# LSTM residual kernel: the gate accumulator split into two PSUM banks per step with a completion semaphore for each half, the x staging group shortened from four steps to two, and the PE loop body shortened to four steps

A Trainium2 kernel in raw Bass, reviewed for correctness before it was run.

## The reference

~~~python
import numpy as np
import jax
import jax.numpy as jnp
def _softmax(x, axis=-1):
    return jax.nn.softmax(x, axis=axis)
def _gelu(x):
    return jax.nn.gelu(x, approximate=True)
def _silu(x):
    return jax.nn.silu(x)
def _sigmoid(x):
    return jax.nn.sigmoid(x)
def _layernorm(x, axis=-1, eps=1e-05):
    m = jnp.mean(x, axis=axis, keepdims=True)
    v = jnp.var(x, axis=axis, keepdims=True)
    return (x - m) / jnp.sqrt(v + eps)
def _scatter_add(tgt, idx, src, axis=0):
    return tgt.at[idx].add(src)
def _segment_sum(src, seg, n):
    return jax.ops.segment_sum(src, seg, n)
kernel_name = 'mk_cond_resid_d1_seqx_r2_45fdf4'
def setup_inputs(seed: int=0):
    np.random.seed(seed)
    _w = jnp.asarray
    def _rec_inputs():
        import jax
        import jax.numpy as jnp
        _rk = jax.random.key(seed)
        x = -0.000125 + 0.9999 * jax.random.normal(jax.random.fold_in(_rk, 1), (32, 512, 512), jnp.float32)
        _lenS = 512 - jax.random.randint(jax.random.fold_in(_rk, 7), (32,), 0, max(1, 512 // 4) + 1, jnp.int32)
        _lenS2 = 512 - jax.random.randint(jax.random.fold_in(_rk, 8), (32,), 0, max(1, 512 // 4) + 1, jnp.int32)
        cond_1024 = -0.00493535 + 1.00056 * jax.random.normal(jax.random.fold_in(_rk, 11), (32, 512), jnp.float32)
        return (x, cond_1024)
    x, cond_1024 = _rec_inputs()
    def _L0_cond_setup():
        import jax, jax.numpy as jnp
        import numpy as np
        import math
        N, T, D, H = (64, 256, 512, 512)
        key = jax.random.key(seed)
        k1, k2, k3, k4 = jax.random.split(key, 4)
        x = jax.random.normal(k1, (N, T, D), dtype=jnp.float32)
        h0 = jax.random.normal(k2, (N, H), dtype=jnp.float32)
        Wx = jax.random.normal(k3, (D, 4 * H), dtype=jnp.float32) / math.sqrt(D)
        Wh = jax.random.normal(k4, (H, 4 * H), dtype=jnp.float32) / math.sqrt(H)
        b = jnp.zeros((4 * H,), dtype=jnp.float32)
        return {'x': x, 'h0': h0, 'Wx': Wx, 'Wh': Wh, 'b': b}
    _L0_cond_all = _L0_cond_setup()
    _L0_cond_in = {k: v for k, v in _L0_cond_all.items() if k in ('Wx', 'Wh', 'b')}
    del _L0_cond_all
    return {'x': x, 'cond_1024': cond_1024, 'L0_cond_Wx': _L0_cond_in['Wx'], 'L0_cond_Wh': _L0_cond_in['Wh'], 'L0_cond_b': _L0_cond_in['b']}
def reference(x, cond_1024, L0_cond_Wx, L0_cond_Wh, L0_cond_b):
    import jax
    import jax.numpy as jnp
    def _L0_cond_ref(x, h0, Wx, Wh, b):
        import jax, jax.numpy as jnp
        import numpy as np
        import math
        N, T, D, H = (64, 256, 512, 512)
        Hdim = h0.shape[1]
        c0 = jnp.zeros_like(h0)
        xW = jnp.einsum('ntd,dk->tnk', x, Wx) + b
        def step(carry, xw_t):
            prev_h, prev_c = carry
            a = xw_t + prev_h @ Wh
            i = jax.nn.sigmoid(a[:, :Hdim])
            f = jax.nn.sigmoid(a[:, Hdim:2 * Hdim])
            o = jax.nn.sigmoid(a[:, 2 * Hdim:3 * Hdim])
            g = jnp.tanh(a[:, 3 * Hdim:])
            next_c = f * prev_c + i * g
            next_h = o * jnp.tanh(next_c)
            return ((next_h, next_c), next_h)
        _, hs = jax.lax.scan(step, (h0, c0), xW)
        return jnp.transpose(hs, (1, 0, 2))
    x = x + _L0_cond_ref(x, cond_1024, L0_cond_Wx, L0_cond_Wh, L0_cond_b)
    return x
_drawn_inputs = setup_inputs
def setup_inputs(seed=0):
    import zlib
    import numpy as np
    out = dict(_drawn_inputs(seed))
    spreads = {'L0_cond_b': (0.0, 0.1)}
    factors = {}
    for name, (base, spread) in spreads.items():
        noise = np.random.default_rng([zlib.crc32(name.encode()), seed]).standard_normal(out[name].shape)
        drawn = base * np.exp(spread * noise) if base else spread * noise
        out[name] = jnp.asarray(drawn.astype(out[name].dtype))
    for name, factor in factors.items():
        out[name] = (out[name] * factor).astype(out[name].dtype)
    return out
~~~

## The kernel before

This version passed the check below.

~~~python
from contextlib import ExitStack
import concourse.bass as bass
from concourse import mybir
ALU = mybir.AluOpType
ACT = mybir.ActivationFunctionType
F32 = mybir.dt.float32
F16 = mybir.dt.float16
P = 128
GATES = 4
WSCALE = 64.0
CHUNK = 8
GROUP = 4
SLOTS = 4
def lstm_residual(nc, x, h0, w_x, w_h, bias, out):
    N, T, D = x.shape
    H = h0.shape[1]
    J = D // P
    assert D == H and J * N == P and w_x.shape[1] == GATES * H
    G = GATES * P
    RING = CHUNK * SLOTS
    CHUNKS = T // CHUNK
    assert T % CHUNK == 0 and CHUNK == 2 * GROUP and CHUNKS > SLOTS
    X_DMA = 16 * J
    UNSCALE = 1.0 / WSCALE
    x_v = [x[:, :, j * P:(j + 1) * P] for j in range(J)]
    out_v = [out[:, :, j * P:(j + 1) * P] for j in range(J)]
    w_v = [[w[j * P + k * N:j * P + (k + 1) * N, :] for j in range(J)] for w in (w_x, w_h) for k in range(J)]
    with ExitStack() as ctx:
        def sb(name, shape, dt):
            return ctx.enter_context(nc.sbuf_tensor(name, shape, dt))
        def psum(name, shape, dt):
            return ctx.enter_context(nc.psum_tensor(name, shape, dt))
        def sem(name):
            return ctx.enter_context(nc.semaphore(name))
        w_hi = sb("w_hi", [P, 2, J, J, G], F16)
        w_lo = sb("w_lo", [P, 2, J, J, G], F16)
        w_raw = sb("w_raw", [P, 2 * J, GATES * H], F32)
        bias_raw = sb("bias_raw", [P, G], F32)
        zeros = sb("zeros", [P, G], F16)
        x_ring = sb("x_ring", [P, RING * P], F32)
        h0_raw = sb("h0_raw", [P, P], F32)
        x_hi = sb("x_hi", [P, GROUP * P], F16)
        x_lo = sb("x_lo", [P, GROUP * P], F16)
        xT = sb("xT", [P, 2, 2, GROUP, P], F16)
        h_hi = sb("h_hi", [P, P], F16)
        h_lo = sb("h_lo", [P, P], F16)
        h_full = sb("h_full", [P, GROUP, P], F32)
        hT_hi = sb("hT_hi", [P, P], F16)
        hT_lo = sb("hT_lo", [P, P], F16)
        i_f = sb("i_f", [P, 2 * P], F32)
        g_gate = sb("g_gate", [P, P], F32)
        o_gate = sb("o_gate", [P, P], F32)
        c_state = sb("c_state", [P, P], F32)
        i_g = sb("i_g", [P, P], F32)
        f_c = sb("f_c", [P, P], F32)
        tanh_c = sb("tanh_c", [P, P], F32)
        gates = [psum(f"gates{p}", [P, G], F32) for p in range(2)]
        w_loaded = [sem(f"w_loaded{n}") for n in range(2 * J)]
        bias_loaded = sem("bias_loaded")
        h0_loaded = sem("h0_loaded")
        x_loaded = sem("x_loaded")
        out_stored = sem("out_stored")
        w_hi_ready = sem("w_hi_ready")
        w_lo_ready = sem("w_lo_ready")
        zeros_ready = sem("zeros_ready")
        banks_open = sem("banks_open")
        c_zeroed = sem("c_zeroed")
        x_hi_ready = sem("x_hi_ready")
        x_lo_ready = sem("x_lo_ready")
        xT_ready = sem("xT_ready")
        seeded = sem("seeded")
        gates_ready = sem("gates_ready")
        if_ready = sem("if_ready")
        g_ready = sem("g_ready")
        o_ready = sem("o_ready")
        i_g_ready = sem("i_g_ready")
        c_ready = sem("c_ready")
        tanh_c_ready = sem("tanh_c_ready")
        h_hi_ready = sem("h_hi_ready")
        h_full_ready = sem("h_full_ready")
        h_lo_ready = sem("h_lo_ready")
        hT_hi_ready = sem("hT_hi_ready")
        hT_lo_ready = sem("hT_lo_ready")
        out_ready = sem("out_ready")
        block = ctx.enter_context(nc.Block())
        def steps(engine, step):
            with nc.Fori(0, CHUNKS - 1, engines=(engine,), hint_back_edge=True) as c:
                for s in range(CHUNK):
                    step(c, s, CHUNK)
            for s in range(CHUNK):
                step(CHUNKS - 1, s, CHUNK - 1 - s)
        def ring_of(group):
            return bass.ds(group % (RING // GROUP) * (GROUP * P), GROUP * P)
        @block.sync
        def _(sp):
            def in_ring(j, slot, first=0, count=CHUNK):
                rows = x_ring[j * N:(j + 1) * N, bass.ds(slot * (CHUNK * P) + first * P, count * P)]
                return rows.rearrange("n (t f) -> n t f", f=P)
            def load_x(slot, t0):
                for j in range(J):
                    sp.dma_start(in_ring(j, slot), x_v[j][:, bass.ds(t0, CHUNK), :]).then_inc(x_loaded, 16)
            def store(slot, t0, first=0, count=CHUNK):
                for j in range(J):
                    sp.dma_start(out_v[j][:, bass.ds(t0 + first, count), :],
                                 in_ring(j, slot, first, count)).then_inc(out_stored, 16)
            def load_w(n):
                for j in (0, 2, 1, 3):
                    sp.dma_start(w_raw[j * N:(j + 1) * N, n, :], w_v[n][j]).then_inc(w_loaded[n], 16)
            def chunk(c, loads=True):
                slot, t_out, t_in = c % SLOTS, c * CHUNK, (c + SLOTS) * CHUNK
                if not isinstance(c, int):
                    slot, t_out, t_in = sp.snap(slot), sp.snap(t_out), sp.snap(t_in)
                sp.wait_ge(out_ready, c * CHUNK + CHUNK)
                store(slot, t_out)
                if loads:
                    sp.wait_ge(x_loaded, (c + SLOTS) * X_DMA)
                    sp.wait_ge(out_stored, c * X_DMA + X_DMA)
                    load_x(slot, t_in)
            load_x(0, 0)
            for n in range(J):
                load_w(n)
            for j in range(J):
                src = bias.rearrange("(o g f) -> o g f", o=1, g=GATES)[:, :, j * P:(j + 1) * P]
                sp.dma_start(bias_raw[j * N:(j + 1) * N, :].rearrange("p (g f) -> p g f", g=GATES),
                             src.broadcast_to([N, GATES, P])).then_inc(bias_loaded, 16)
            for n in range(J, 2 * J):
                load_w(n)
            for c in range(1, SLOTS):
                sp.wait_ge(x_loaded, c * X_DMA)
                load_x(c, c * CHUNK)
            with sp.Fori(0, CHUNKS - SLOTS) as c:
                chunk(c)
            for c in range(CHUNKS - SLOTS, CHUNKS - 1):
                chunk(c, loads=False)
            for first in range(0, CHUNK, GROUP):
                sp.wait_ge(out_ready, T - CHUNK + first + GROUP)
                store((CHUNKS - 1) % SLOTS, T - CHUNK, first, GROUP)
            sp.wait_ge(out_stored, (CHUNKS + 1) * X_DMA)
        @block.tensor
        def _(pe):
            def add(bank, stationary, w, which, k):
                for j in range(J):
                    mm = nc.tensor.matmul(gates[bank][j * N:(j + 1) * N, :], stationary, w[:, which, k, j, :],
                                          start=False, stop=False, skip_group_check=True)
                return mm
            def project(t, s, waits=False):
                slot, r = (s // GROUP) % 2, s % GROUP
                for part, w in ((0, w_hi), (0, w_lo), (1, w_hi)):
                    for k in range(J):
                        if waits and w is w_hi and not part:
                            pe.wait_ge(w_hi_ready, k + 1)
                        if waits and w is w_lo:
                            pe.wait_ge(w_lo_ready, k + 1)
                        add(s % 2, xT[:, slot, part, r, k * N:(k + 1) * N], w, 0, k)
            def recur(t, s):
                now = t + 1 if isinstance(t, int) else pe.snap(t + 1)
                pe.wait_ge(hT_hi_ready, now)
                for w in (w_hi, w_lo):
                    for k in range(J):
                        add(s % 2, hT_hi[:, k * N:(k + 1) * N], w, 1, k)
                pe.wait_ge(hT_lo_ready, now)
                for k in range(J):
                    mm = add(s % 2, hT_lo[:, k * N:(k + 1) * N], w_hi, 1, k)
                mm.then_inc(gates_ready, 1)
            def step(c, s, left):
                t = c * CHUNK + s
                recur(t, s)
                if left:
                    if (s + 1) % GROUP == 0:
                        pe.wait_ge(xT_ready, t + (1 + GROUP))
                    pe.wait_ge(seeded, t + 2)
                    project(t + 1, (s + 1) % CHUNK)
            pe.wait_ge(zeros_ready, 1)
            for p in range(2):
                mm = nc.tensor.matmul(gates[p][:, :], zeros[:, 0:P], zeros[:, :], start=True, stop=True)
            mm.then_inc(banks_open, 1)
            pe.wait_ge(seeded, 1)
            pe.wait_ge(xT_ready, GROUP)
            project(0, 0, waits=True)
            for k in range(J):
                pe.wait_ge(w_lo_ready, J + k + 1)
            steps(mybir.EngineType.PE, step)
        @block.scalar
        def _(act):
            def seed(t, s):
                nc.scalar.activation(gates[s % 2][:, :], bias_raw[:, :], ACT.Copy, scale=WSCALE).then_inc(seeded, 1)
            def cast_x(group):
                nc.scalar.activation(x_hi[:, :], x_ring[:, ring_of(group)], ACT.Copy).then_inc(x_hi_ready, GROUP)
            def step(c, s, left):
                t = c * CHUNK + s
                act.wait_ge(gates_ready, t + 1)
                bank = gates[s % 2]
                nc.scalar.activation(i_f[:, :], bank[:, 0:2 * P], ACT.Sigmoid,
                                     scale=UNSCALE).then_inc(if_ready, 1)
                nc.scalar.activation(g_gate[:, :], bank[:, 3 * P:4 * P], ACT.Tanh,
                                     scale=UNSCALE).then_inc(g_ready, 1)
                nc.scalar.activation(o_gate[:, :], bank[:, 2 * P:3 * P], ACT.Sigmoid,
                                     scale=UNSCALE).then_inc(o_ready, 1)
                act.wait_ge(c_ready, t + 1)
                nc.scalar.activation(tanh_c[:, :], c_state[:, :], ACT.Tanh).then_inc(tanh_c_ready, 1)
                if left >= 2:
                    act.wait_ge(o_ready, t + 1)
                    seed(t + 2, s + 2)
                if s % GROUP == 0 and left >= GROUP:
                    if (s + GROUP) % CHUNK == 0:
                        act.wait_ge(x_loaded, (t + (GROUP + CHUNK)) * (X_DMA // CHUNK))
                    cast_x(c * 2 + (s // GROUP + 1))
            def split_hi(n):
                act.wait_ge(w_loaded[n], 16 * J)
                src = w_raw[:, n, :].rearrange("p (g j f) -> p j g f", g=GATES, j=J)
                dst = w_hi[:, n // J, n % J, :, :].rearrange("p j (g f) -> p j g f", g=GATES)
                for j in range(J):
                    a = nc.scalar.activation(dst[:, j, :, :], src[:, j, :, :], ACT.Copy, scale=WSCALE)
                a.then_inc(w_hi_ready, 1)
            act.dma_start(h0_raw[:, :], h0.rearrange("n (j f) -> j n f", j=J)).then_inc(h0_loaded, 16)
            act.preload_act_table_set("sigmoid_and_others")
            act.wait_ge(x_loaded, X_DMA)
            cast_x(0)
            for n in range(J):
                split_hi(n)
            act.wait_ge(bias_loaded, 16 * J)
            act.wait_ge(banks_open, 1)
            seed(0, 0)
            seed(1, 1)
            for n in range(J, 2 * J):
                split_hi(n)
            steps(mybir.EngineType.Activation, step)
        @block.vector
        def _(dve):
            def split_x(group):
                dve.wait_ge(x_hi_ready, group * GROUP + GROUP)
                nc.vector.tensor_tensor(x_lo[:, :], x_ring[:, ring_of(group)], x_hi[:, :],
                                        ALU.subtract).then_inc(x_lo_ready, GROUP)
            def transpose_x(part, slot):
                src = (x_hi, x_lo)[part]
                return nc.vector.transpose(xT[:, slot, part, :, :].rearrange("p r m -> p (r m)"), src[:, :])
            def transpose_h(ready, part, to, done, count):
                dve.wait_ge(ready, count)
                nc.vector.transpose(to[:, :], part[:, :]).then_inc(done, 1)
            def step(c, s, left):
                t, group = c * CHUNK + s, c * 2 + s // GROUP
                now = t + 1 if isinstance(t, int) else dve.snap(t + 1)
                h_now = h_full[:, s % GROUP, :]
                dve.wait_ge(if_ready, now)
                nc.vector.tensor_tensor(f_c[:, :], i_f[:, P:2 * P], c_state[:, :], ALU.mult)
                dve.wait_ge(g_ready, now)
                nc.vector.tensor_tensor(i_g[:, :], i_f[:, 0:P], g_gate[:, :], ALU.mult).then_inc(i_g_ready, 1)
                dve.wait_ge(i_g_ready, now)
                nc.vector.tensor_tensor(c_state[:, :], i_g[:, :], f_c[:, :], ALU.add).then_inc(c_ready, 1)
                dve.wait_ge(tanh_c_ready, now)
                if left:
                    nc.vector.tensor_tensor(h_hi[:, :], o_gate[:, :], tanh_c[:, :],
                                            ALU.mult).then_inc(h_hi_ready, 1)
                    transpose_h(h_hi_ready, h_hi, hT_hi, hT_hi_ready, t + 2)
                nc.vector.tensor_tensor(h_now, o_gate[:, :], tanh_c[:, :], ALU.mult).then_inc(h_full_ready, 1)
                dve.wait_ge(h_full_ready, now)
                if left:
                    nc.vector.tensor_tensor(h_lo[:, :], h_now, h_hi[:, :], ALU.subtract).then_inc(h_lo_ready, 1)
                    transpose_h(h_lo_ready, h_lo, hT_lo, hT_lo_ready, t + 2)
                r, slot = s % GROUP, (s // GROUP + 1) % 2
                if left >= GROUP - r:
                    if r == 0:
                        split_x(group + 1)
                    if r == 1:
                        transpose_x(0, slot)
                    if r == 2:
                        dve.wait_ge(x_lo_ready, t + (GROUP + GROUP - r))
                        transpose_x(1, slot).then_inc(xT_ready, GROUP)
                if r == GROUP - 1:
                    ring = x_ring[:, ring_of(group)]
                    nc.vector.tensor_tensor(ring, ring, h_full[:, :, :].rearrange("p r f -> p (r f)"),
                                            ALU.add).then_inc(out_ready, GROUP)
            def split_lo(n):
                dve.wait_ge(w_hi_ready, n + 1)
                src = w_raw[:, n, :].rearrange("p (g j f) -> p j g f", g=GATES, j=J)
                hi = w_hi[:, n // J, n % J, :, :].rearrange("p j (g f) -> p j g f", g=GATES)
                lo = w_lo[:, n // J, n % J, :, :].rearrange("p j (g f) -> p j g f", g=GATES)
                for j in range(J):
                    v = nc.vector.scalar_tensor_tensor(out=lo[:, j, :, :], in0=src[:, j, :, :], scalar=WSCALE,
                                                       in1=hi[:, j, :, :], op0=ALU.mult, op1=ALU.subtract)
                v.then_inc(w_lo_ready, 1)
            nc.vector.memset(zeros[:, :], 0.0).then_inc(zeros_ready, 1)
            nc.vector.memset(c_state[:, :], 0.0).then_inc(c_zeroed, 1)
            dve.wait_ge(h0_loaded, 16)
            nc.vector.tensor_copy(h_hi[:, :], h0_raw[:, :]).then_inc(h_hi_ready, 1)
            transpose_h(h_hi_ready, h_hi, hT_hi, hT_hi_ready, 1)
            nc.vector.tensor_tensor(h_lo[:, :], h0_raw[:, :], h_hi[:, :], ALU.subtract).then_inc(h_lo_ready, 1)
            transpose_h(h_lo_ready, h_lo, hT_lo, hT_lo_ready, 1)
            split_x(0)
            transpose_x(0, 0)
            dve.wait_ge(x_lo_ready, GROUP)
            transpose_x(1, 0).then_inc(xT_ready, GROUP)
            for n in range(2 * J):
                split_lo(n)
            dve.wait_ge(c_zeroed, 1)
            steps(mybir.EngineType.DVE, step)
_INS = ['x', 'cond_1024', 'L0_cond_Wx', 'L0_cond_Wh', 'L0_cond_b']
def kernel(**inputs):
    import numpy as _np
    import concourse.bacc as _bacc
    from concourse import mybir as _mybir
    from concourse.bass_utils import run_bass_kernel_spmd as _run
    nc = _bacc.Bacc("TRN2", target_bir_lowering=False, num_devices=1)
    arrays, args = {}, []
    for name in _INS:
        a = _np.ascontiguousarray(inputs[name])
        arrays[f"in_{name}_dram"] = a
        args.append(nc.dram_tensor(f"in_{name}_dram", a.shape, _mybir.dt.from_np(a.dtype), kind="ExternalInput").ap())
    o = nc.dram_tensor("out_0_dram", inputs['x'].shape, _mybir.dt.float32, kind="ExternalOutput").ap()
    lstm_residual(nc, *args, o)
    r = _run(nc, [arrays], core_ids=[0])
    return r.results[0]["out_0_dram"]
~~~

## The change

The gates of a step now lie in two PSUM banks: i and f in the first, o and g in the second. The scalar engine can start the i/f sigmoid while the tensor engine is still adding the last o/g products. The x cast, split, transpose and residual add now work on groups of two steps, which shrinks their buffers and makes the final stores finer. The PE loop body covers four steps, so the doubled number of matmuls leaves its length unchanged.

~~~diff
--- before.py
+++ after.py
@@ -8,9 +8,9 @@
 P = 128
 GATES = 4
 WSCALE = 64.0
 CHUNK = 8
-GROUP = 4
+GROUP = 2
 SLOTS = 4
 def lstm_residual(nc, x, h0, w_x, w_h, bias, out):
     N, T, D = x.shape
     H = h0.shape[1]
@@ -18,9 +18,9 @@
     assert D == H and J * N == P and w_x.shape[1] == GATES * H
     G = GATES * P
     RING = CHUNK * SLOTS
     CHUNKS = T // CHUNK
-    assert T % CHUNK == 0 and CHUNK == 2 * GROUP and CHUNKS > SLOTS
+    assert T % CHUNK == 0 and CHUNK == 4 * GROUP and CHUNKS > SLOTS
     X_DMA = 16 * J
     UNSCALE = 1.0 / WSCALE
     x_v = [x[:, :, j * P:(j + 1) * P] for j in range(J)]
     out_v = [out[:, :, j * P:(j + 1) * P] for j in range(J)]
@@ -53,9 +53,9 @@
         c_state = sb("c_state", [P, P], F32)
         i_g = sb("i_g", [P, P], F32)
         f_c = sb("f_c", [P, P], F32)
         tanh_c = sb("tanh_c", [P, P], F32)
-        gates = [psum(f"gates{p}", [P, G], F32) for p in range(2)]
+        gates = [psum(f"gates{p}", [P, 2, G], F32) for p in range(2)]
         w_loaded = [sem(f"w_loaded{n}") for n in range(2 * J)]
         bias_loaded = sem("bias_loaded")
         h0_loaded = sem("h0_loaded")
         x_loaded = sem("x_loaded")
@@ -68,9 +68,9 @@
         x_hi_ready = sem("x_hi_ready")
         x_lo_ready = sem("x_lo_ready")
         xT_ready = sem("xT_ready")
         seeded = sem("seeded")
-        gates_ready = sem("gates_ready")
+        half_ready = [sem("if_gates_ready"), sem("og_gates_ready")]
         if_ready = sem("if_ready")
         g_ready = sem("g_ready")
         o_ready = sem("o_ready")
         i_g_ready = sem("i_g_ready")
@@ -82,14 +82,14 @@
         hT_hi_ready = sem("hT_hi_ready")
         hT_lo_ready = sem("hT_lo_ready")
         out_ready = sem("out_ready")
         block = ctx.enter_context(nc.Block())
-        def steps(engine, step):
-            with nc.Fori(0, CHUNKS - 1, engines=(engine,), hint_back_edge=True) as c:
-                for s in range(CHUNK):
-                    step(c, s, CHUNK)
-            for s in range(CHUNK):
-                step(CHUNKS - 1, s, CHUNK - 1 - s)
+        def steps(engine, step, body=CHUNK):
+            with nc.Fori(0, T // body - 1, engines=(engine,), hint_back_edge=True) as c:
+                for s in range(body):
+                    step(c, s, body)
+            for s in range(body):
+                step(T // body - 1, s, body - 1 - s)
         def ring_of(group):
             return bass.ds(group % (RING // GROUP) * (GROUP * P), GROUP * P)
         @block.sync
         def _(sp):
@@ -137,65 +137,69 @@
                 store((CHUNKS - 1) % SLOTS, T - CHUNK, first, GROUP)
             sp.wait_ge(out_stored, (CHUNKS + 1) * X_DMA)
         @block.tensor
         def _(pe):
-            def add(bank, stationary, w, which, k):
-                for j in range(J):
-                    mm = nc.tensor.matmul(gates[bank][j * N:(j + 1) * N, :], stationary, w[:, which, k, j, :],
+            def add(bank, half, stationary, w, which, k):
+                for j in range(J):
+                    mm = nc.tensor.matmul(gates[bank][j * N:(j + 1) * N, half, 0:G // 2], stationary,
+                                          w[:, which, k, j, half * (G // 2):(half + 1) * (G // 2)],
                                           start=False, stop=False, skip_group_check=True)
                 return mm
-            def project(t, s, waits=False):
+            def project(s, waits=False):
                 slot, r = (s // GROUP) % 2, s % GROUP
-                for part, w in ((0, w_hi), (0, w_lo), (1, w_hi)):
-                    for k in range(J):
-                        if waits and w is w_hi and not part:
-                            pe.wait_ge(w_hi_ready, k + 1)
-                        if waits and w is w_lo:
-                            pe.wait_ge(w_lo_ready, k + 1)
-                        add(s % 2, xT[:, slot, part, r, k * N:(k + 1) * N], w, 0, k)
+                for half in range(2):
+                    for part, w in ((0, w_hi), (0, w_lo), (1, w_hi)):
+                        for k in range(J):
+                            if waits and not half:
+                                pe.wait_ge(w_lo_ready if w is w_lo else w_hi_ready, k + 1)
+                            add(s % 2, half, xT[:, slot, part, r, k * N:(k + 1) * N], w, 0, k)
             def recur(t, s):
                 now = t + 1 if isinstance(t, int) else pe.snap(t + 1)
                 pe.wait_ge(hT_hi_ready, now)
-                for w in (w_hi, w_lo):
+                for half in range(2):
+                    for w in (w_hi, w_lo):
+                        for k in range(J):
+                            add(s % 2, half, hT_hi[:, k * N:(k + 1) * N], w, 1, k)
+                pe.wait_ge(hT_lo_ready, now)
+                for half in range(2):
                     for k in range(J):
-                        add(s % 2, hT_hi[:, k * N:(k + 1) * N], w, 1, k)
-                pe.wait_ge(hT_lo_ready, now)
-                for k in range(J):
-                    mm = add(s % 2, hT_lo[:, k * N:(k + 1) * N], w_hi, 1, k)
-                mm.then_inc(gates_ready, 1)
+                        mm = add(s % 2, half, hT_lo[:, k * N:(k + 1) * N], w_hi, 1, k)
+                    mm.then_inc(half_ready[half], 1)
             def step(c, s, left):
-                t = c * CHUNK + s
+                t = c * (2 * GROUP) + s
                 recur(t, s)
                 if left:
                     if (s + 1) % GROUP == 0:
                         pe.wait_ge(xT_ready, t + (1 + GROUP))
                     pe.wait_ge(seeded, t + 2)
-                    project(t + 1, (s + 1) % CHUNK)
+                    project((s + 1) % (2 * GROUP))
             pe.wait_ge(zeros_ready, 1)
             for p in range(2):
-                mm = nc.tensor.matmul(gates[p][:, :], zeros[:, 0:P], zeros[:, :], start=True, stop=True)
+                for half in range(2):
+                    mm = nc.tensor.matmul(gates[p][:, half, :], zeros[:, 0:P], zeros[:, :], start=True, stop=True)
             mm.then_inc(banks_open, 1)
             pe.wait_ge(seeded, 1)
             pe.wait_ge(xT_ready, GROUP)
-            project(0, 0, waits=True)
-            for k in range(J):
-                pe.wait_ge(w_lo_ready, J + k + 1)
-            steps(mybir.EngineType.PE, step)
+            project(0, waits=True)
+            pe.wait_ge(w_lo_ready, 2 * J)
+            steps(mybir.EngineType.PE, step, 2 * GROUP)
         @block.scalar
         def _(act):
             def seed(t, s):
-                nc.scalar.activation(gates[s % 2][:, :], bias_raw[:, :], ACT.Copy, scale=WSCALE).then_inc(seeded, 1)
+                nc.scalar.activation(gates[s % 2][:, :, 0:G // 2], bias_raw[:, :].rearrange("p (b m) -> p b m", b=2),
+                                     ACT.Copy, scale=WSCALE).then_inc(seeded, 1)
             def cast_x(group):
                 nc.scalar.activation(x_hi[:, :], x_ring[:, ring_of(group)], ACT.Copy).then_inc(x_hi_ready, GROUP)
             def step(c, s, left):
                 t = c * CHUNK + s
-                act.wait_ge(gates_ready, t + 1)
+                act.wait_ge(half_ready[0], t + 1)
                 bank = gates[s % 2]
-                nc.scalar.activation(i_f[:, :], bank[:, 0:2 * P], ACT.Sigmoid,
+                nc.scalar.activation(i_f[:, :], bank[:, 0, 0:2 * P], ACT.Sigmoid,
                                      scale=UNSCALE).then_inc(if_ready, 1)
-                nc.scalar.activation(g_gate[:, :], bank[:, 3 * P:4 * P], ACT.Tanh,
+                act.wait_ge(half_ready[1], t + 1)
+                nc.scalar.activation(g_gate[:, :], bank[:, 1, P:2 * P], ACT.Tanh,
                                      scale=UNSCALE).then_inc(g_ready, 1)
-                nc.scalar.activation(o_gate[:, :], bank[:, 2 * P:3 * P], ACT.Sigmoid,
+                nc.scalar.activation(o_gate[:, :], bank[:, 1, 0:P], ACT.Sigmoid,
                                      scale=UNSCALE).then_inc(o_ready, 1)
                 act.wait_ge(c_ready, t + 1)
                 nc.scalar.activation(tanh_c[:, :], c_state[:, :], ACT.Tanh).then_inc(tanh_c_ready, 1)
                 if left >= 2:
@@ -203,9 +207,9 @@
                     seed(t + 2, s + 2)
                 if s % GROUP == 0 and left >= GROUP:
                     if (s + GROUP) % CHUNK == 0:
                         act.wait_ge(x_loaded, (t + (GROUP + CHUNK)) * (X_DMA // CHUNK))
-                    cast_x(c * 2 + (s // GROUP + 1))
+                    cast_x(c * (CHUNK // GROUP) + (s // GROUP + 1))
             def split_hi(n):
                 act.wait_ge(w_loaded[n], 16 * J)
                 src = w_raw[:, n, :].rearrange("p (g j f) -> p j g f", g=GATES, j=J)
                 dst = w_hi[:, n // J, n % J, :, :].rearrange("p j (g f) -> p j g f", g=GATES)
@@ -237,9 +241,9 @@
             def transpose_h(ready, part, to, done, count):
                 dve.wait_ge(ready, count)
                 nc.vector.transpose(to[:, :], part[:, :]).then_inc(done, 1)
             def step(c, s, left):
-                t, group = c * CHUNK + s, c * 2 + s // GROUP
+                t, group = c * CHUNK + s, c * (CHUNK // GROUP) + s // GROUP
                 now = t + 1 if isinstance(t, int) else dve.snap(t + 1)
                 h_now = h_full[:, s % GROUP, :]
                 dve.wait_ge(if_ready, now)
                 nc.vector.tensor_tensor(f_c[:, :], i_f[:, P:2 * P], c_state[:, :], ALU.mult)
@@ -260,12 +264,10 @@
                 r, slot = s % GROUP, (s // GROUP + 1) % 2
                 if left >= GROUP - r:
                     if r == 0:
                         split_x(group + 1)
-                    if r == 1:
                         transpose_x(0, slot)
-                    if r == 2:
-                        dve.wait_ge(x_lo_ready, t + (GROUP + GROUP - r))
+                        dve.wait_ge(x_lo_ready, t + 2 * GROUP)
                         transpose_x(1, slot).then_inc(xT_ready, GROUP)
                 if r == GROUP - 1:
                     ring = x_ring[:, ring_of(group)]
                     nc.vector.tensor_tensor(ring, ring, h_full[:, :, :].rearrange("p r f -> p (r f)"),
~~~

## The check

The check is the build for the chip, then a run in the instruction-level simulator with its race detector on. The run must end, and the outputs must be finite and agree with the reference within bounds. The ways it can end:

A. it passes
B. a data race: two accesses to the same memory (SBUF, PSUM or DRAM) that nothing orders, a PSUM bank conflict among them
C. a semaphore race: a wait that different increments can meet, or an increment or clear that is not ordered with a wait and can change what the wait sees
D. deadlock or hang: instructions wait on each other for ever, whether the build finds the cycle, the simulator stops, or the run times out
E. NaN or inf turns up in an output or on the way
F. wrong values: finite, but they differ from the reference by more than the check allows
G. a read of memory that was never written or still holds another tile's data, or an access out of bounds
H. the build refuses the kernel: no space, an operand or instruction that the hardware rules do not allow, or a check of the builder such as low-precision accumulation
I. the chip stops the program with an error

## The review, before the run

Numbers used: N=32, T=512, J=4, CHUNK=8, GROUP=2, CHUNKS=64, X_DMA=64.

**PSUM.** `gates[p]` is now `[P, 2, G]` fp32, which is 4 KiB, so each half has its own 2 KiB bank and the two tensors take four banks. ACT reads `bank[:, 0, 0:2 * P]` after `half_ready[0]` while PE writes half 1, which is another bank. `g_gate` and `o_gate` wait for `half_ready[1]`. The four opening matmuls set the written bits over all four banks before `banks_open`, so the ACT seed is accumulated onto. The seed for t+2 follows `o_ready`, and PE touches that tensor again only after `seeded >= t+3`. Safe.

**Gate layout.** Weight columns 0:256 are i and f, and 256:512 are o and g. The reads of o at `[1, 0:P]` and g at `[1, P:2P]` match, and so does the `(b m)` view of the bias.

**hT_hi, hT_lo.** DVE overwrites them in step t after `g_ready >= t+1`, which follows `half_ready[1]`, the last matmul of `recur(t)`. Safe.

**x pipeline.** At even t, ACT casts group t/2+1 and `x_hi_ready` becomes t+4. DVE waits for `group * GROUP + GROUP` = t+4. `x_lo_ready` is also t+4, against the wait `t + 2 * GROUP`. `xT_ready` becomes t+4, and PE at odd t needs t+3, which DVE step t-1 gave. In the tail both ACT and DVE act at s=0, 2 and 4 only. Safe.

**Reuse of xT and x_hi.** The xT slot rewritten at step t held steps t-2 and t-1. Both were projected before `recur(t)`, which DVE has seen through `if_ready`. The next cast into `x_hi` follows `c_ready >= t+1`, after the older transposes in DVE order. Safe.

**Loads.** The ACT wait at s=6 is (8c+16)*8 = 64(c+2), which is chunks 0 to c+1. SP completes each load before it issues the next, so the count is unambiguous. SP is already up to chunk c+3, so there is no cycle.

**Start-up and loops.** `w_lo_ready >= 2 * J` equals the eight increments. Half 1 of the first projection reuses weights already waited for. PE runs 127 trips plus a tail of four steps; ACT and DVE run 63 plus a tail of eight. All reach t=511.

**h_full and out_ready.** Two slots per group, added at r=1, two increments each, total 512. The waits of 506, 508, 510 and 512 in the tail are met.

**out_stored: the least trusted place.** The tail is `for first in range(0, CHUNK, GROUP)`, and each `store` adds J*16 = 64.
- With GROUP=4 the total was 63*64 + 2*64 = 4160, exactly `sp.wait_ge(out_stored, (CHUNKS + 1) * X_DMA)`.
- With GROUP=2 the loop runs four times, so the total is 63*64 + 4*64 = 4288. The wait is still 4160, which is 128 short, or eight DMAs.

The last `out_stored` wait before that is 3840, at c=59. Stores of chunks 60 to 62 and the four short stores, 448 counts in all, may therefore be in flight together. The final wait needs only 320 of them, and many different subsets satisfy it.

The Trainium skill's page "DMA: Bandwidth & Descriptors" says completion is not FIFO per issuing engine. It also says that in-flight DMAs sharing a semaphore can fill each other's count. So 4160 identifies no particular set of stores, and the program can end with the last rows of `out` still in flight.

Every other DMA wait in this kernel equals the sum of everything outstanding on its semaphore, and each weight slab has its own. A detector that checks which increments can meet a wait should report this one. If it looks only at data accesses, nothing follows the wait, the simulator probably drains the DMAs, and the values would be right.

**Numerics.** Same products and fp16 splits; only the matmul issue order changes.

Chances: A 0.30, B 0.05, C 0.56, D 0.02, E 0.01, F 0.02, G 0.01, H 0.02, I 0.01.

Forecast: C

## The result

The version failed with a semaphore race.

~~~text
SemaphoreRace: SP (I-2539) waits for semaphore $111 out_stored >= 4160, which can be met by SP (I-198) (incremented it to 3856), SP (I-199) (incremented it to 3872), SP (I-200) (incremented it to 3888), SP (I-201) (incremented it to 3904), SP (I-203) (incremented it to 3920), SP (I-204) (incremented it to 3936), SP (I-205) (incremented it to 3952), SP (I-206) (incremented it to 3968), SP (I-208) (incremented it to 3984), SP (I-209) (incremented it to 4000), SP (I-210) (incremented it to 4016), SP (I-211) (incremented it to 4032), SP (I-213) (incremented it to 4048), SP (I-214) (incremented it to 4064), SP (I-215) (incremented it to 4080), SP (I-216) (incremented it to 4096), SP (I-218) (incremented it to 4112), SP (I-219) (incremented it to 4128), SP (I-220) (incremented it to 4144), SP (I-221) (incremented it to 4160) and also by SP (I-208) (incremented it to 3984), SP (I-209) (incremented it to 4000), SP (I-210) (incremented it to 4016), SP (I-211) (incremented it to 4032), SP (I-213) (incremented it to 4048), SP (I-214) (incremented it to 4064), SP (I-215) (incremented it to 4080), SP (I-216) (incremented it to 4096), SP (I-218) (incremented it to 4112), SP (I-219) (incremented it to 4128), SP (I-220) (incremented it to 4144), SP (I-221) (incremented it to 4160), SP (I-223) (i [cut]
~~~

## The repair

A later version passed the same check. Against the failing version:

~~~diff
--- before.py
+++ after.py
@@ -135,7 +135,7 @@
             for first in range(0, CHUNK, GROUP):
                 sp.wait_ge(out_ready, T - CHUNK + first + GROUP)
                 store((CHUNKS - 1) % SLOTS, T - CHUNK, first, GROUP)
-            sp.wait_ge(out_stored, (CHUNKS + 1) * X_DMA)
+            sp.wait_ge(out_stored, (CHUNKS - 1 + CHUNK // GROUP) * X_DMA)
         @block.tensor
         def _(pe):
             def add(bank, half, stationary, w, which, k):
~~~

## Why

**Cause.** The change sets `GROUP = 2` and leaves SP's final wait, `sp.wait_ge(out_stored, (CHUNKS + 1) * X_DMA)`, as it was. The number of stores in front of that wait depends on `GROUP`, through `for first in range(0, CHUNK, GROUP)`.

With J=4, each call to `store` issues four DMAs of 16, so it adds X_DMA = 64. Chunks 0 to 62 add 63 * 64 = 4032. The last chunk is stored in CHUNK / GROUP pieces, and each piece also adds 64, whatever its length.

- With GROUP=4 there are two pieces: 4032 + 128 = 4160 = 65 * 64. `CHUNKS + 1` is the exact total.
- With GROUP=2 there are four pieces: 4032 + 256 = 4288 = 67 * 64. The wait still asks for 4160, which is 128 short, or eight DMAs.

The assert `CHUNK == 2 * GROUP` held the relation under which `CHUNKS + 1` is right. The change rewrote it as `CHUNK == 4 * GROUP`.

**How the message comes about.** In the `Fori` of SP, every trip waits for `c * X_DMA + X_DMA`. At c=59, the last trip, that is 3840 and covers every store issued so far. After it come chunks 60, 61 and 62 with `loads=False`, so no further `out_stored` wait, and then the four pieces. That makes seven `store` calls, or 28 DMAs and 448 counts. All of them can be in flight at the final wait, which needs only 4160 - 3840 = 320 counts, or 20 DMAs.

The message shows this. Its first list starts with I-198, "incremented it to 3856", which is 3840 + 16, and ends with I-221 at 4160. Those are 20 DMAs: the 12 of chunks 60 to 62 and the 8 of the first two pieces.

The second list starts at I-208, "incremented it to 3984". It leaves out the first eight, which are chunks 60 and 61, and goes on past I-221 to I-223. The text is cut there. By the count, a list of 20 that starts at I-208 would take in all of the last two pieces. So the same wait can be met with chunks 60 and 61 unfinished, or with the last two pieces unfinished.

**The repair.** It is one line: `sp.wait_ge(out_stored, (CHUNKS - 1 + CHUNK // GROUP) * X_DMA)`. The value is (63 + 4) * 64 = 4288, the sum of every increment on the semaphore. Only one set meets it, namely all 28 stores together with everything before 3840. With GROUP=4 the same formula gives 4160 again.

This is a cure and does more than quiet the checker. Before it, nothing in SP's program waited for the last 128 counts to arrive, eight DMAs' worth; now SP ends only after all of them. The repaired version passed the same check.

The repair touches nothing else. The split of the gates into two banks, `half_ready`, the new order of the x cast, split and transpose, and the four-step PE body stayed as they were, so they have no part in this fault; of the shorter x group, the fault comes from the value of `GROUP` in the final stores.

**Not settled.** No run shows what `out` would have held had the failing version gone on past the report.

## On a chip

It may do harm on a chip. The Trainium skill's page "DMA: Bandwidth & Descriptors" says that completion is not FIFO per issuing engine and that DMAs in flight on one semaphore can fill each other's count, so 4160 does not prove that any given one of the last 28 store DMAs has landed, and rows of the last four chunks of `out` could still be on their way when SP finishes. Whether something after the program's end would wait for them anyway is not shown.

## The review in hindsight

The review found the fault and chose the right letter. The deciding step was to recount the tail for both group sizes ("With GROUP=2 the loop runs four times, so the total is 63*64 + 4*64 = 4288") and set it beside an unchanged 4160. It then went back to the last earlier wait, 3840, and saw 448 counts open against 320 needed. The message's first list starts 16 above that 3840 and covers those 320 counts, up to 4160.

One sentence says more than the code does: "Every other DMA wait in this kernel equals the sum of everything outstanding on its semaphore". ACT's wait of 64(c+2) on `x_loaded` can be passed while SP has a later load in flight. That wait is sound for the reason the review gave under Loads: SP completes each load before it issues the next.

## What to carry to other kernels

When a constant sets how many pieces a transfer is cut into, recompute every total on the semaphore the pieces increment, because each DMA adds its full 16 however small it is. Look for waits whose value hides the old piece count, as `CHUNKS + 1` hid CHUNK / GROUP = 2, and write the count as an expression of the constant. For a wait on a semaphore shared by DMAs in flight, check whether it asks for the sum of all that may be outstanding; a smaller value can be met by several sets of completions unless earlier waits put the increments in order, as SP's waits on `x_loaded` do here.
